# Mamba selective-scan block between two half-step FP6-quantised feed-forward layers with residuals

A Trainium2 kernel in raw Bass, and a series of changes to it. Each change is traced through the code, then its result is given.

The kernel handles 16 blocks of 512 tokens. `walk` runs every engine through 64 slots per block, in which the scan of block b overlaps the front end of block b+1 (first feed-forward layer, second norm, in-projection, convolution) and the back end of block b-1 (out-projection, second feed-forward layer, store). SP issues all DMAs, Pool forms bx, u and the inverse roots, ScalarE evaluates activations and evacuates PSUM, TensorE does matmuls and transposes, and VectorE does the scan, the normalisation with quantisation and the gates. Work on 128-token tiles is placed at fixed slots by `tile_starting`. Semaphores with counts computed from block, tile or channel numbers order the engines' work in the walk, and `mid.x` and `mid.xn` borrow the storage of `w_in[1]` and `conv_in` while those are idle.

## The inputs

The reference program's inputs, by name, type and shape:

~~~text
L0_attn_x: float32 [4, 2048, 512]
L0_attn_norm_w: float32 [512]
L0_attn_W_in: float32 [512, 2048]
L0_attn_conv_w: float32 [1024, 1, 4]
L0_attn_conv_b: float32 [1024]
L0_attn_W_x: float32 [1024, 33]
L0_attn_w_dt: float32 [1024]
L0_attn_b_dt: float32 [1024]
L0_attn_A_log: float32 [1024, 16]
L0_attn_D_param: float32 [1024]
L0_attn_W_out: float32 [1024, 512]
L0_ffn_weight: float32 [512, 512]
L0_ffn_bias: float32 [512]
~~~

## The kernel

This version passes the check below.

~~~python
from contextlib import ExitStack
from types import SimpleNamespace
import concourse.bass as bass
from concourse import mybir
B_SZ, T_LEN, DM, DI, NS, DCONV = 4, 2048, 512, 1024, 16, 4
P = 128
BT = 512
BLOCKS = B_SZ * T_LEN // BT
TILES = BT // P
KM = DM // P
CH = DI // P
NP = 1 + 2 * NS
PAIRS = NS // 2
SLOTS = CH * PAIRS
UNITS = 2 * SLOTS
RING = 4
QB = 32
NQ = DM // QB
FP6_MAX = 7.5
LN_EPS, RMS_EPS, Q_EPS = 1e-5, 1e-6, 1e-30
GRID_MAGIC = 1.5 * 2.0 ** 20
EXPONENT = 0x7F800000
X_LOAD, X_STATS, X_RSTD, X_QUANT, X_TRANS, X_EVAC, X_FFN, X_RES, X_RSTD2, X_NORM2, X_TRANS2, X_EVAC2 = (
    0, 2, 3, 4, 5, 6, 7, 8, 9, 10, 11, 12)
PRE_STEP = 5
W_SLOT = (0, 27)
X_SLOT = [28, 31, 35, 38, 42, 45, 49, 52]
PROJ_SLOT, PROJ_EVAC, PARAM_SLOT, DT_SLOT = 56, 57, 57, 60
Y_LOAD, Y_OUT, Y_RES, Y_RSTD, Y_QUANT, Y_TRANS, Y_EVAC, Y_FFN, Y_LAST, Y_STORE = 0, 2, 4, 5, 6, 7, 8, 9, 10, 11
POST_STEP = 8
(STATS, MOMENTS, NORMED, ABSMAX, SCALE, RSCALE, SCALED, EXPS, MAGIC, ROUND1, ROUND2, DEQUANT,
 RESIDUAL) = range(1, 14)
PRE_DVE = DEQUANT
RESIDUAL2, STATS2, MOMENTS2, NORMED2, RMSED = range(1, 6)
MID_DVE = RMSED
POST_DVE = RESIDUAL + 1
VAR_EPS, RSTD, BIASED = range(1, 4)
FFN_POOL = BIASED
VAR_EPS2, RSTD2, VAR_RMS, RSTD_RMS, SUMMED = range(1, 6)
MID_POOL = SUMMED
CONV_STEPS = 5
SP_STEPS = 4
def pre_fills():
    f = []
    for j in range(TILES):
        f += [(PRE_STEP * j + X_TRANS, "trans", j), (PRE_STEP * j + X_FFN, "ffn", j),
              (PRE_STEP * j + X_TRANS2, "trans2", j)]
    for c in range(CH):
        f += [(X_SLOT[c], "x", c), (X_SLOT[c] + 2, "z", c)]
    f.append((PROJ_SLOT, "proj", 0))
    return sorted(f)
def build(nc, x_d, norm_w_d, w_in_d, conv_w_d, conv_b_d, w_x_d, w_dt_d, b_dt_d, a_log_d, d_d, w_out_d,
          ffn_w_d, ffn_b_d, out_d):
    f32, u32 = mybir.dt.float32, mybir.dt.uint32
    ALU, ACT, AX = mybir.AluOpType, mybir.ActivationFunctionType, mybir.AxisListType
    ctx = ExitStack()
    with ctx:
        def sb(name, shape, dt=f32):
            return ctx.enter_context(nc.sbuf_tensor(name, shape, dt))
        def sem(name):
            return ctx.enter_context(nc.semaphore(name))
        params_d = nc.dram_tensor("params_d", [NP, BT], f32, kind="Internal").ap()
        skip_d = nc.dram_tensor("skip_d", [2, TILES, P, DM], f32, kind="Internal").ap()
        w_out = sb("w_out", [P, CH, DM])
        ffn_wT = sb("ffn_wT", [P, KM, DM])
        w_x = sb("w_x", [P, CH, NP])
        ident = sb("ident", [P, P])
        half_bias = sb("half_bias", [P, DM])
        neg_a = sb("neg_a", [P, CH, NS])
        norm_w = sb("norm_w", [P, KM])
        conv_w = sb("conv_w", [P, CH, DCONV])
        conv_b = sb("conv_b", [P, CH])
        w_dt = sb("w_dt", [P, CH])
        b_dt = sb("b_dt", [P, CH])
        d_par = sb("d_par", [P, CH])
        minus_half = sb("minus_half", [P, 1])
        b_all = sb("b_all", [P, NS, BT])
        c_all = sb("c_all", [P, NS, BT])
        xc = [sb(f"xc{i}", [P, CH, BT]) for i in range(2)]
        zs = [sb(f"zs{i}", [P, CH, BT]) for i in range(2)]
        dt_raw = sb("dt_raw", [P, BT])
        dt = sb("dt", [P, 2, BT])
        dt_pos = sb("dt_pos", [P, BT])
        u = sb("u", [P, 2, BT])
        bx = sb("bx", [P, 2, 2, BT])
        prod = sb("prod", [P, RING, BT])
        state = sb("state", [P, CH * NS])
        states = sb("states", [P, B_SZ, CH * NS])
        w_in = [sb(f"w_in_{i}", [P, KM, P]) for i in "xz"]
        xnT = sb("xnT", [P, KM, BT])
        conv_in = sb("conv_in", [P, BT + DCONV - 1])
        tail = sb("tail", [P, CH, DCONV - 1])
        tails = sb("tails", [P, B_SZ, CH * (DCONV - 1)])
        def ffn_buffers(name, nx):
            return SimpleNamespace(
                x=[sb(f"{name}_x{i}", [P, DM]) for i in range(nx)], l=sb(f"{name}_l", [P, DM]),
                q=sb(f"{name}_q", [P, DM]), qT=sb(f"{name}_qT", [P, KM, P]),
                stats=sb(f"{name}_stats", [P, 6]), mv=sb(f"{name}_mv", [P, 2]), ve=sb(f"{name}_ve", [P, 1]),
                rstd=sb(f"{name}_rstd", [P, 1]), amax=sb(f"{name}_amax", [P, NQ]),
                s=sb(f"{name}_s", [P, NQ]), rs=sb(f"{name}_rs", [P, NQ]),
                dve=sem(f"{name}_dve"), pool=sem(f"{name}_pool"),
                trans=sem(f"{name}_transposed"), qT_ready=sem(f"{name}_qT_ready"),
                ffn=sem(f"{name}_ffn_out"))
        pre = ffn_buffers("pre", 2)
        mid = SimpleNamespace(
            x=w_in[1][:, :, :].rearrange("p k c -> p (k c)"),
            xn=conv_in[:, DCONV - 1:],
            stats=sb("mid_stats", [P, 6]),
            mv=sb("mid_mv", [P, 2]), ve=sb("mid_ve", [P, 1]), rstd=sb("mid_rstd", [P, 1]),
            rrms=sb("mid_rrms", [P, 1]), dve=sem("mid_dve"), pool=sem("mid_pool"))
        post = ffn_buffers("post", 2)
        params = pre.qT[:, :, :].rearrange("p k c -> p (k c)")[0:NP, :]
        hs = ctx.enter_context(nc.psum_tensor("hs", [P, RING, BT], f32))
        ys = ctx.enter_context(nc.psum_tensor("ys", [P, 2, BT], f32))
        pre.bank = ctx.enter_context(nc.psum_tensor("pre_bank", [P, BT], f32))
        post.bank = ctx.enter_context(nc.psum_tensor("post_bank", [P, BT], f32))
        consts_loaded = sem("consts_loaded")
        ffn_w_loaded = sem("ffn_w_loaded")
        x_loaded = [sem(f"x_loaded{i}") for i in range(2)]
        w_in_loaded = [sem(f"w_in_loaded_{i}") for i in "xz"]
        params_stored = sem("params_stored")
        dt_raw_loaded = sem("dt_raw_loaded")
        b_loaded = [sem(f"b_loaded{q}") for q in range(PAIRS)]
        c_loaded = [sem(f"c_loaded{q}") for q in range(PAIRS)]
        skip_stored = sem("skip_stored")
        skip_loaded = [sem(f"skip_loaded{i}") for i in range(2)]
        out_stored = [sem(f"out_stored{i}") for i in range(2)]
        ident_made = sem("ident_made")
        pool_consts = sem("pool_consts")
        set_dve = sem("set_dve")
        set_act = sem("set_act")
        set_pe = sem("set_pe")
        waits_passed = {e.engine: sem(f"waits_passed_{n}")
                        for n, e in (("sp", nc.sync), ("pool", nc.gpsimd), ("dve", nc.vector))}
        trans2 = sem("normed_transposed")
        xnT_ready = sem("xnT_ready")
        x_proj = sem("x_proj")
        z_proj = sem("z_proj")
        proj = sem("ssm_proj")
        conv_in_ready = sem("conv_in_ready")
        conv_dve = sem("conv_dve")
        tail_swap = sem("tail_swap")
        xc_ready = sem("xc_ready")
        zs_ready = sem("zs_ready")
        params_ready = sem("params_ready")
        softplus = sem("softplus")
        dt_ready = sem("dt_ready")
        u_ready = sem("u_ready")
        decay_ready = sem("decay_ready")
        bx_ready = sem("bx_ready")
        scanned = sem("scanned")
        state_kept = sem("state_kept")
        state_swap = sem("state_swap")
        prod_ready = sem("prod_ready")
        summed = sem("summed")
        gate_dve = sem("gate_dve")
        out_proj = sem("out_proj")
        fills = pre_fills()
        def wait(eng, s, value):
            if isinstance(value, int) and value <= 0:
                return
            eng.wait_ge(s, value)
        def wait_by_itself(eng, s, value):
            if isinstance(value, int) and value <= 0:
                return
            eng.wait_ge(s, value)
            eng.sem_inc(waits_passed[eng.engine], 1)
        def tile_starting(m, first, step):
            j, r = divmod(m - first, step)
            return j if r == 0 and 0 <= j < TILES else None
        def per_block(x):
            return x[:, :].rearrange("p (n q) -> p n q", q=QB)
        def spread(s):
            return s[:, :].rearrange("p (n o) -> p n o", o=1).to_broadcast((P, NQ, QB))
        def walk(eng, slot):
            for m in range(SLOTS):
                slot(-1, 1, m, scan=False, pre_on=True, post_on=False)
            for m in range(SLOTS):
                slot(0, 0, m, scan=True, pre_on=True, post_on=False)
            with eng.Fori(0, (BLOCKS - 2) // 2) as pair:
                for half in range(2):
                    for m in range(SLOTS):
                        slot(pair * 2 + (1 + half), 1 - half, m, scan=True, pre_on=True, post_on=True)
            for m in range(SLOTS):
                slot(BLOCKS - 1, 1, m, scan=True, pre_on=False, post_on=True)
            for m in range(SLOTS):
                slot(BLOCKS, 0, m, scan=False, pre_on=False, post_on=True)
        block = ctx.enter_context(nc.Block())
        @block.sync
        def _(sp):
            sp.dma_start(zs[0][:, 0:KM, :], ffn_w_d.rearrange("(r p) k -> p r k", p=P)).then_inc(ffn_w_loaded, 16)
            with nc.allow_non_contiguous_dma(reason="small constants, once"):
                for dst, src in ((neg_a[:, :, :], a_log_d.rearrange("(c p) n -> p c n", p=P)),
                                 (norm_w[:, :], norm_w_d.rearrange("(c p) -> p c", p=P)),
                                 (conv_w[:, :, :], conv_w_d.rearrange("(c p) o k -> p c (o k)", p=P)),
                                 (conv_b[:, :], conv_b_d.rearrange("(c p) -> p c", p=P)),
                                 (w_dt[:, :], w_dt_d.rearrange("(c p) -> p c", p=P)),
                                 (b_dt[:, :], b_dt_d.rearrange("(c p) -> p c", p=P)),
                                 (d_par[:, :], d_d.rearrange("(c p) -> p c", p=P)),
                                 (half_bias[:, :], ffn_b_d.rearrange("(o n) -> o n", o=1).to_broadcast((P, DM))),
                                 (w_x[:, :, :], w_x_d.rearrange("(c p) n -> p c n", p=P)),
                                 (w_out[:, :, :], w_out_d.rearrange("(c p) n -> p c n", p=P))):
                    sp.dma_start(dst, src).then_inc(consts_loaded, 16)
            def slot(b, par, m, scan, pre_on, post_on):
                if pre_on:
                    nb = b + 1
                    j = tile_starting(m, X_LOAD, PRE_STEP)
                    if j is not None:
                        wait_by_itself(sp, mid.dve, (nb * TILES + j - 2) * MID_DVE + RESIDUAL2)
                        sp.dma_start(pre.x[j % 2][:, :], x_d[nb, j * P:(j + 1) * P, :])\
                            .then_inc(x_loaded[j % 2], 16)
                    j = tile_starting(m, X_TRANS2 + 1, PRE_STEP)
                    if j is not None:
                        t = nb * TILES + j
                        wait_by_itself(sp, mid.pool, t * MID_POOL + SUMMED)
                        wait_by_itself(sp, skip_loaded[j % 2], ((nb - 2) * (TILES // 2) + j // 2 + 1) * 16)
                        sp.dma_start(skip_d[1 - par, j], pre.l[:, :]).then_inc(skip_stored, 16)
                    for c in range(CH):
                        for i in range(2):
                            if m == (W_SLOT[i] if c == 0 else X_SLOT[c - 1] + 2 * i + 1):
                                if i and c == 0:
                                    wait_by_itself(sp, mid.pool, (nb + 1) * TILES * MID_POOL)
                                    wait_by_itself(sp, mid.dve, (nb + 1) * TILES * MID_DVE)
                                wait_by_itself(sp, (x_proj, z_proj)[i], nb * CH + c)
                                sp.dma_start(w_in[i][:, :, :], w_in_d[i * CH + c]).then_inc(w_in_loaded[i], 16)
                    if m == PARAM_SLOT:
                        wait_by_itself(sp, params_ready, nb + 1)
                        for q in range(PAIRS):
                            wait_by_itself(sp, c_loaded[q], nb * 16)
                            wait_by_itself(sp, b_loaded[q], nb * 16)
                        sp.dma_start(params_d, params).then_inc(params_stored, 16)
                        wait_by_itself(sp, params_stored, (nb + 1) * 16)
                        wait_by_itself(sp, softplus, (nb * CH - 1) * SP_STEPS + 2)
                        sp.dma_start(dt_raw[:, :], params_d[0:1, :].to_broadcast((P, BT)))\
                            .then_inc(dt_raw_loaded, 16)
                        for q in range(PAIRS):
                            rows = [params_d[r + 2 * q:r + 2 * q + 2, :].rearrange("(o a) t -> o a t", o=1)
                                    .to_broadcast((P, 2, BT)) for r in (1, 1 + NS)]
                            wait_by_itself(sp, bx_ready, nb * SLOTS - PAIRS + q + 1)
                            sp.dma_start(b_all[:, 2 * q:2 * q + 2, :], rows[0]).then_inc(b_loaded[q], 16)
                            wait_by_itself(sp, prod_ready, nb * UNITS - NS + 2 * q + 2)
                            sp.dma_start(c_all[:, 2 * q:2 * q + 2, :], rows[1]).then_inc(c_loaded[q], 16)
                if post_on:
                    pb = b - 1
                    j = tile_starting(m, Y_LOAD, POST_STEP)
                    if j is not None:
                        t = pb * TILES + j
                        wait_by_itself(sp, skip_stored, (t + 1) * 16)
                        wait_by_itself(sp, out_stored[j % 2], (pb * (TILES // 2) + j // 2) * 16)
                        sp.dma_start(post.x[j % 2][:, :], skip_d[1 - par, j])\
                            .then_inc(skip_loaded[j % 2], 16)
                    j = tile_starting(m, Y_LAST, POST_STEP)
                    if j is not None:
                        wait_by_itself(sp, post.dve, (pb * TILES + j) * POST_DVE + 1 + RESIDUAL)
                        sp.dma_start(out_d[pb, j * P:(j + 1) * P, :], post.x[j % 2][:, :])\
                            .then_inc(out_stored[j % 2], 16)
            walk(sp, slot)
            for i in range(2):
                sp.wait_ge(out_stored[i], BLOCKS * TILES // 2 * 16)
        @block.gpsimd
        def _(pool):
            pool.memset(ident[:, :], 0.0).then_inc(ident_made, 1)
            pool.wait_ge(ident_made, 1)
            pool.affine_select(out=ident[:, :], in_=ident[:, :], compare_op=ALU.not_equal, fill=1.0,
                               base=0, pattern=[[-1, P]], channel_multiplier=1).then_inc(ident_made, 1)
            pool.memset(minus_half[:, :], -0.5).then_inc(pool_consts, 1)
            pool.wait_ge(consts_loaded, 10 * 16)
            pool.tensor_scalar(half_bias[:, :], half_bias[:, :], 0.5, None, ALU.mult).then_inc(pool_consts, 1)
            pool.wait_ge(pool_consts, 2)
            def inverse_root(f, steps, t, first, scale, eps, out, moments):
                wait_by_itself(pool, f.dve, moments)
                wait_by_itself(pool, f.pool, t * steps + first - 1)
                pool.tensor_scalar(f.ve[:, :], f.mv[:, 1:2], scale, eps, ALU.mult, ALU.add).then_inc(f.pool, 1)
                pool.wait_ge(f.pool, t * steps + first)
                pool.tensor_tensor(out[:, :], f.ve[:, :], minus_half[:, :], ALU.pow).then_inc(f.pool, 1)
            def slot(b, par, m, scan, pre_on, post_on):
                if scan:
                    k, q = divmod(m, PAIRS)
                    g = b * CH + k
                    n2 = b * SLOTS + m
                    if q == 0:
                        pool.wait_ge(u_ready, g + 1)
                    wait(pool, b_loaded[q], (b + 1) * 16)
                    wait(pool, scanned, 2 * n2 - 2)
                    pool.tensor_tensor(bx[:, m % 2, :, :],
                                       u[:, k % 2, :].rearrange("p (o t) -> p o t", o=1).to_broadcast((P, 2, BT)),
                                       b_all[:, 2 * q:2 * q + 2, :], ALU.mult).then_inc(bx_ready, 1)
                    if q == 6 and k < CH - 1:
                        make_u(g + 1, (k + 1) % 2, xc[par][:, k + 1, :])
                if pre_on:
                    nb = b + 1
                    j = tile_starting(m, X_RSTD, PRE_STEP)
                    if j is not None:
                        t = nb * TILES + j
                        inverse_root(pre, FFN_POOL, t, VAR_EPS, 1.0, LN_EPS, pre.rstd, t * PRE_DVE + MOMENTS)
                    j = tile_starting(m, X_TRANS, PRE_STEP)
                    if j is not None:
                        t = nb * TILES + j
                        pool.wait_ge(pre.dve, t * PRE_DVE + NORMED)
                        pool.tensor_add(pre.x[j % 2][:, :], pre.x[j % 2][:, :], half_bias[:, :])\
                            .then_inc(pre.pool, 1)
                    j = tile_starting(m, X_RSTD2, PRE_STEP)
                    if j is not None:
                        t = nb * TILES + j
                        inverse_root(mid, MID_POOL, t, VAR_EPS2, 1.0, LN_EPS, mid.rstd, t * MID_DVE + MOMENTS2)
                        inverse_root(mid, MID_POOL, t, VAR_RMS, 1.0 + RMS_EPS, RMS_EPS * LN_EPS, mid.rrms,
                                     t * MID_DVE + MOMENTS2)
                    j = tile_starting(m, X_TRANS2, PRE_STEP)
                    if j is not None:
                        t = nb * TILES + j
                        pool.wait_ge(mid.dve, t * MID_DVE + NORMED2)
                        pool.tensor_add(pre.l[:, :], pre.l[:, :], mid.x[:, :]).then_inc(mid.pool, 1)
                    if m == SLOTS - 1:
                        make_u(nb * CH, 0, xc[1 - par][:, 0, :])
                if post_on:
                    pb = b - 1
                    j = tile_starting(m, Y_RSTD, POST_STEP)
                    if j is not None:
                        t = pb * TILES + j
                        inverse_root(post, FFN_POOL, t, VAR_EPS, 1.0, LN_EPS, post.rstd,
                                     t * POST_DVE + 1 + MOMENTS)
                    j = tile_starting(m, Y_TRANS, POST_STEP)
                    if j is not None:
                        t = pb * TILES + j
                        pool.wait_ge(post.dve, t * POST_DVE + 1 + NORMED)
                        pool.tensor_add(post.x[j % 2][:, :], post.x[j % 2][:, :], half_bias[:, :])\
                            .then_inc(post.pool, 1)
            def make_u(g, p, x):
                wait(pool, dt_ready, g + 1)
                wait(pool, xc_ready, g + 1)
                wait(pool, bx_ready, (g - 1) * PAIRS)
                pool.tensor_tensor(u[:, p, :], dt[:, p, :], x, ALU.mult).then_inc(u_ready, 1)
            walk(pool, slot)
        @block.scalar
        def _(act):
            act.wait_ge(consts_loaded, 10 * 16)
            act.activation(neg_a[:, :, :], neg_a[:, :, :], ACT.Exp).then_inc(set_act, 1)
            act.wait_ge(set_act, 1)
            act.activation(neg_a[:, :, :], neg_a[:, :, :], ACT.Copy, scale=-1.0).then_inc(set_act, 1)
            act.wait_ge(set_act, 2)
            for r in range(KM):
                act.wait_ge(set_pe, r + 1)
                act.activation(ffn_wT[:, r, :], hs[:, r, :], ACT.Copy).then_inc(set_act, 1)
            def evacuate(f, t, fills_before):
                act.wait_ge(f.trans, t + 1)
                wait(act, f.ffn, t)
                if f is pre and fills_before is not None:
                    wait(act, params_stored, fills_before)
                act.activation(f.qT[:, :, :].rearrange("p k c -> p (k c)"), f.bank[:, :], ACT.Copy)\
                    .then_inc(f.qT_ready, 1)
            def softplus_step(g, p, c, step, b):
                base = g * SP_STEPS
                if step == 1:
                    wait(act, dt_raw_loaded, (b + 1) * 16)
                    wait(act, u_ready, g - 1)
                    wait(act, decay_ready, (g - 1) * NS)
                    act.activation(dt[:, p, :], dt_raw[:, :], ACT.Abs, scale=w_dt[:, c:c + 1],
                                   bias=b_dt[:, c:c + 1]).then_inc(softplus, 1)
                elif step == 2:
                    wait(act, dt_ready, g)
                    act.activation(dt_pos[:, :], dt_raw[:, :], ACT.Relu, scale=w_dt[:, c:c + 1],
                                   bias=b_dt[:, c:c + 1]).then_inc(softplus, 1)
                elif step == 3:
                    wait(act, softplus, base + 1)
                    act.activation(dt[:, p, :], dt[:, p, :], ACT.Exp, scale=-1.0).then_inc(softplus, 1)
                else:
                    wait(act, softplus, base + 3)
                    act.activation(dt[:, p, :], dt[:, p, :], ACT.Ln, bias=1.0).then_inc(softplus, 1)
            def slot(b, par, m, scan, pre_on, post_on):
                if scan:
                    k, q = divmod(m, PAIRS)
                    g = b * CH + k
                    if q == 0:
                        act.wait_ge(dt_ready, g + 1)
                    for h in range(2):
                        n = b * UNITS + 2 * m + h
                        wait(act, prod_ready, n - RING + 1)
                        if h == 0:
                            wait(act, state_kept, b * SLOTS + m - RING // 2 + 1)
                        act.activation(hs[:, (2 * m + h) % RING, :], dt[:, k % 2, :], ACT.Exp,
                                       scale=neg_a[:, k, 2 * q + h:2 * q + h + 1]).then_inc(decay_ready, 1)
                    if k < CH - 1 and q in (2, 3, 4):
                        for step in {2: (1, 2), 3: (3,), 4: (4,)}[q]:
                            softplus_step(g + 1, (k + 1) % 2, k + 1, step, b)
                if pre_on:
                    nb = b + 1
                    j = tile_starting(m, X_EVAC, PRE_STEP)
                    if j is not None:
                        evacuate(pre, nb * TILES + j, nb * 16)
                    j = tile_starting(m, X_EVAC2, PRE_STEP)
                    if j is not None:
                        act.wait_ge(trans2, nb * TILES + j + 1)
                        wait(act, z_proj, nb * CH)
                        for kk in range(KM):
                            ins = act.activation(xnT[:, kk, j * P:(j + 1) * P], pre.bank[:, kk * P:(kk + 1) * P],
                                                 ACT.Copy, scale=norm_w[:, kk:kk + 1])
                        ins.then_inc(xnT_ready, 1)
                    for c in range(CH):
                        g = nb * CH + c
                        if m == X_SLOT[c] + 1:
                            act.wait_ge(x_proj, g + 1)
                            wait(act, conv_dve, g * CONV_STEPS)
                            act.activation(conv_in[:, DCONV - 1:], pre.bank[:, :], ACT.Copy)
                            wait(act, gate_dve, (g - 2 * CH + 1) * 2)
                            act.activation(xc[1 - par][:, c, :], pre.bank[:, :], ACT.Identity,
                                           scale=conv_w[:, c, DCONV - 1:DCONV], bias=conv_b[:, c:c + 1])\
                                .then_inc(conv_in_ready, 1)
                        if m == X_SLOT[c] + 3:
                            act.wait_ge(z_proj, g + 1)
                            wait(act, out_proj, (nb - 1) * TILES)
                            act.activation(zs[1 - par][:, c, :], pre.bank[:, :], ACT.Silu).then_inc(zs_ready, 1)
                            act.wait_ge(conv_dve, (g + 1) * CONV_STEPS)
                            act.activation(xc[1 - par][:, c, :], xc[1 - par][:, c, :], ACT.Silu)\
                                .then_inc(xc_ready, 1)
                    if m == PROJ_EVAC:
                        act.wait_ge(proj, nb + 1)
                        act.wait_ge(pre.ffn, (nb + 1) * TILES)
                        act.activation(params, pre.bank[0:NP, :], ACT.Copy).then_inc(params_ready, 1)
                    if m in (DT_SLOT, DT_SLOT + 1):
                        for step in ((1, 2), (3, 4))[m - DT_SLOT]:
                            softplus_step(nb * CH, 0, 0, step, nb)
                if post_on:
                    j = tile_starting(m, Y_EVAC, POST_STEP)
                    if j is not None:
                        evacuate(post, (b - 1) * TILES + j, None)
            walk(act, slot)
        @block.tensor
        def _(pe):
            pe.wait_ge(ident_made, 2)
            pe.wait_ge(consts_loaded, 10 * 16)
            pe.wait_ge(set_dve, SET_READY)
            for kk in range(KM):
                for r in range(KM):
                    ins = pe.transpose(hs[:, kk, r * P:(r + 1) * P], xc[0][:, r, kk * P:(kk + 1) * P], ident[:, :])
                ins.then_inc(set_pe, 1)
            pe.wait_ge(set_act, 2 + KM)
            def transposes(bank, src, done):
                for kk in range(KM):
                    ins = pe.transpose(bank[:, kk * P:(kk + 1) * P], src[:, kk * P:(kk + 1) * P], ident[:, :])
                ins.then_inc(done, 1)
            def ffn(f, t):
                pe.wait_ge(f.qT_ready, t + 1)
                for kk in range(KM):
                    ins = pe.matmul(f.bank[:, :], f.qT[:, kk, :], ffn_wT[:, kk, :], start=kk == 0, stop=kk == KM - 1)
                ins.then_inc(f.ffn, 1)
            def bank_read(nb, fill):
                i = fills.index(fill)
                if i == 0:
                    kind, c, nb = "proj", 0, nb - 1
                else:
                    _, kind, c = fills[i - 1]
                t, g = nb * TILES + c, nb * CH + c
                s, value = {"trans": (pre.qT_ready, t + 1), "ffn": (mid.dve, t * MID_DVE + RESIDUAL2),
                            "trans2": (xnT_ready, t + 1), "x": (conv_in_ready, g + 1), "z": (zs_ready, g + 1),
                            "proj": (params_ready, nb + 1)}[kind]
                wait(pe, s, value)
            def add_unit(b, par, unit):
                k, i = divmod(unit % UNITS, NS)
                n = b * UNITS + unit
                if i == 0:
                    wait(pe, gate_dve, (b * CH + k - 1) * 2 - 1)
                pe.wait_ge(prod_ready, n + 1)
                pe.matmul(ys[:, k % 2, :], ident[:, :], prod[:, unit % RING, :], start=i == 0, stop=i == NS - 1)\
                    .then_inc(summed, 1)
            def slot(b, par, m, scan, pre_on, post_on):
                if scan:
                    for h in range(2):
                        if m or h or post_on:
                            add_unit(b, par, 2 * m + h - 1)
                elif post_on and m == 0:
                    add_unit(b, par, -1)
                if pre_on:
                    nb = b + 1
                    for fill in fills:
                        if fill[0] != m:
                            continue
                        _, kind, c = fill
                        bank_read(nb, fill)
                        t, g = nb * TILES + c, nb * CH + c
                        if kind == "trans":
                            pe.wait_ge(pre.dve, t * PRE_DVE + DEQUANT)
                            transposes(pre.bank, pre.q, pre.trans)
                        elif kind == "ffn":
                            ffn(pre, t)
                        elif kind == "trans2":
                            pe.wait_ge(mid.dve, t * MID_DVE + RMSED)
                            transposes(pre.bank, mid.xn, trans2)
                        elif kind in "xz":
                            i = "xz".index(kind)
                            pe.wait_ge(w_in_loaded[i], (g + 1) * 16)
                            pe.wait_ge(xnT_ready, (nb + 1) * TILES)
                            for kk in range(KM):
                                ins = pe.matmul(pre.bank[:, :], w_in[i][:, kk, :], xnT[:, kk, :],
                                                start=kk == 0, stop=kk == KM - 1)
                            ins.then_inc((x_proj, z_proj)[i], 1)
                        else:
                            pe.wait_ge(xc_ready, (nb + 1) * CH)
                            for c in range(CH):
                                ins = pe.matmul(pre.bank[0:NP, :], w_x[:, c, :], xc[1 - par][:, c, :],
                                                start=c == 0, stop=c == CH - 1)
                            ins.then_inc(proj, 1)
                if post_on:
                    pb = b - 1
                    j = tile_starting(m, Y_OUT, POST_STEP)
                    if j is not None:
                        t = pb * TILES + j
                        pe.wait_ge(gate_dve, (pb + 1) * CH * 2)
                        wait(pe, post.dve, (t - 1) * POST_DVE + 1 + RESIDUAL)
                        for c in range(CH):
                            ins = pe.matmul(post.bank[:, :], zs[1 - par][:, c, j * P:(j + 1) * P], w_out[:, c, :],
                                            start=c == 0, stop=c == CH - 1)
                        ins.then_inc(out_proj, 1)
                    j = tile_starting(m, Y_TRANS, POST_STEP)
                    if j is not None:
                        pe.wait_ge(post.dve, (pb * TILES + j) * POST_DVE + 1 + DEQUANT)
                        transposes(post.bank, post.q, post.trans)
                    j = tile_starting(m, Y_FFN, POST_STEP)
                    if j is not None:
                        ffn(post, pb * TILES + j)
            walk(pe, slot)
        @block.vector
        def _(dve):
            dve.memset(state[:, :], 0.0)
            dve.memset(states[:, :, :], 0.0)
            dve.memset(tail[:, :, :], 0.0)
            dve.memset(tails[:, :, :], 0.0).then_inc(set_dve, 1)
            w, q, magic, step, tie = (zs[0][:, 0:KM, :], xc[0][:, 0:KM, :], xc[1][:, 0:KM, :],
                                      xc[1][:, KM:, :], zs[1][:, 0:KM, :])
            w4, q4 = (v.rearrange("p r (n q) -> p (r n) q", q=QB) for v in (w, q))
            amax, scale, rscale = (zs[1][:, KM, i * KM * NQ:(i + 1) * KM * NQ] for i in range(3))
            def bc(v):
                return v.rearrange("p (n o) -> p n o", o=1).to_broadcast((P, KM * NQ, QB))
            done = [1]
            def chain(ins):
                ins.then_inc(set_dve, 1)
                done[0] += 1
                dve.wait_ge(set_dve, done[0])
            dve.wait_ge(set_dve, 1)
            dve.wait_ge(ffn_w_loaded, 16)
            chain(dve.tensor_reduce(amax, w4, AX.X, ALU.max, apply_absolute_value=True))
            chain(dve.tensor_scalar(scale, amax, 1.0 / FP6_MAX, Q_EPS, ALU.mult, ALU.max))
            chain(dve.reciprocal(rscale, scale))
            chain(dve.tensor_tensor(q4, w4, bc(rscale), ALU.mult))
            chain(dve.tensor_scalar(magic.bitcast(u32), q.bitcast(u32), EXPONENT, None, ALU.bitwise_and))
            chain(dve.tensor_scalar(step, magic, 1.0, 0.125, ALU.max, ALU.mult))
            chain(dve.tensor_scalar(magic, step, 8.0 * GRID_MAGIC, None, ALU.mult))
            chain(dve.tensor_tensor(tie, q, magic, ALU.add))
            chain(dve.tensor_tensor(tie, tie, magic, ALU.subtract))
            chain(dve.tensor_tensor(magic, tie, q, ALU.subtract))
            chain(dve.scalar_tensor_tensor(out=magic, in0=magic, scalar=2.0, in1=step, op0=ALU.mult,
                                           op1=ALU.is_equal))
            chain(dve.tensor_tensor(magic, magic, step, ALU.mult))
            chain(dve.tensor_tensor(q, tie, magic, ALU.subtract))
            chain(dve.tensor_tensor(q4, q4, bc(scale), ALU.mult))
            assert done[0] == SET_READY
            dve.wait_ge(set_act, 2 + KM)
            dve.wait_ge(pool_consts, 2)
            def normalise(f, base, x):
                def wait_step(s):
                    dve.wait_ge(f.dve, base + s)
                dve.tensor_scalar(f.l[:, :], x[:, :], f.mv[:, 0:1], f.rstd[:, 0:1], ALU.subtract, ALU.mult)\
                    .then_inc(f.dve, 1)
                yield
                wait_step(NORMED)
                dve.tensor_reduce(f.amax[:, :], per_block(f.l), AX.X, ALU.max, apply_absolute_value=True)\
                    .then_inc(f.dve, 1)
                yield
                wait_step(ABSMAX)
                dve.tensor_scalar(f.s[:, :], f.amax[:, :], 1.0 / FP6_MAX, Q_EPS, ALU.mult, ALU.max).then_inc(f.dve, 1)
                yield
                wait_step(SCALE)
                dve.reciprocal(f.rs[:, :], f.s[:, :]).then_inc(f.dve, 1)
                yield
                wait_step(RSCALE)
                dve.tensor_tensor(per_block(f.q), per_block(f.l), spread(f.rs), ALU.mult).then_inc(f.dve, 1)
                yield
                wait_step(SCALED)
                dve.tensor_scalar(f.l[:, :].bitcast(u32), f.q[:, :].bitcast(u32), EXPONENT, None, ALU.bitwise_and)\
                    .then_inc(f.dve, 1)
                yield
                wait_step(EXPS)
                dve.tensor_scalar(f.l[:, :], f.l[:, :], 1.0, GRID_MAGIC, ALU.max, ALU.mult).then_inc(f.dve, 1)
                yield
                wait_step(MAGIC)
                dve.tensor_tensor(f.q[:, :], f.q[:, :], f.l[:, :], ALU.add).then_inc(f.dve, 1)
                yield
                wait_step(ROUND1)
                dve.tensor_tensor(f.q[:, :], f.q[:, :], f.l[:, :], ALU.subtract).then_inc(f.dve, 1)
                yield
                wait_step(ROUND2)
                dve.tensor_tensor(per_block(f.q), per_block(f.q), spread(f.s), ALU.mult).then_inc(f.dve, 1)
                yield
            def moments(f, x, base, step):
                dve.bn_stats(f.stats[:, :], x[:, :]).then_inc(f.dve, 1)
                yield
                wait_by_itself(dve, f.dve, base + step)
                dve.bn_aggr(f.mv[:, :], f.stats[:, :]).then_inc(f.dve, 1)
                yield
            def ffn_residual(f, t, x, out, done):
                dve.wait_ge(f.ffn, t + 1)
                dve.wait_ge(f.pool, t * FFN_POOL + BIASED)
                dve.scalar_tensor_tensor(out=out[:, :], in0=f.bank[:, :], scalar=0.5, in1=x[:, :], op0=ALU.mult,
                                         op1=ALU.add).then_inc(done, 1)
                yield
            def pre_steps(nb, par, m):
                j = tile_starting(m, X_STATS, PRE_STEP)
                if j is not None:
                    base = (nb * TILES + j) * PRE_DVE
                    tile_of_buffer = nb * (TILES // 2) + j // 2
                    dve.wait_ge(x_loaded[j % 2], (tile_of_buffer + 1) * 16)
                    wait(dve, pre.dve, base)
                    yield from moments(pre, pre.x[j % 2], base, STATS)
                j = tile_starting(m, X_QUANT, PRE_STEP)
                if j is not None:
                    t = nb * TILES + j
                    dve.wait_ge(pre.pool, t * FFN_POOL + RSTD)
                    wait(dve, pre.trans, t)
                    wait(dve, skip_stored, (t - 1) * 16)
                    yield from normalise(pre, t * PRE_DVE, pre.x[j % 2])
                j = tile_starting(m, X_RES, PRE_STEP)
                if j is not None:
                    t = nb * TILES + j
                    base = t * MID_DVE
                    wait(dve, mid.pool, t * MID_POOL)
                    wait(dve, z_proj, nb * CH)
                    yield from ffn_residual(pre, t, pre.x[j % 2], mid.x, mid.dve)
                    dve.wait_ge(mid.dve, base + RESIDUAL2)
                    yield from moments(mid, mid.x, base, STATS2)
                j = tile_starting(m, X_NORM2, PRE_STEP)
                if j is not None:
                    t = nb * TILES + j
                    base = t * MID_DVE
                    dve.wait_ge(mid.pool, t * MID_POOL + RSTD_RMS)
                    wait(dve, skip_stored, t * 16)
                    wait(dve, pre.dve, (t + (j < TILES - 1)) * PRE_DVE + PRE_DVE)
                    dve.tensor_scalar(pre.l[:, :], mid.x[:, :], mid.mv[:, 0:1], mid.rstd[:, 0:1], ALU.subtract,
                                      ALU.mult).then_inc(mid.dve, 1)
                    yield
                    wait(dve, trans2, t)
                    wait(dve, conv_dve, nb * CH * CONV_STEPS)
                    dve.tensor_scalar(mid.xn[:, :], mid.x[:, :], mid.mv[:, 0:1], mid.rrms[:, 0:1], ALU.subtract,
                                      ALU.mult).then_inc(mid.dve, 1)
                    yield
                if m == X_SLOT[0] and not (isinstance(nb, int) and nb == 0):
                    flat = tail[:, :, :].rearrange("p c k -> p (c k)")
                    wait_by_itself(dve, conv_dve, nb * CH * CONV_STEPS)
                    dve.tensor_copy(tails[:, (nb - 1) % B_SZ, :], flat).then_inc(tail_swap, 1)
                    yield
                    wait_by_itself(dve, tail_swap, nb * 2 - 1)
                    dve.tensor_copy(flat, tails[:, nb % B_SZ, :]).then_inc(tail_swap, 1)
                    yield
                for c in range(CH):
                    if m != X_SLOT[c] + 2:
                        continue
                    base = (nb * CH + c) * CONV_STEPS
                    y = xc[par][:, c, :]
                    def tap(i):
                        return dve.scalar_tensor_tensor(out=y, in0=conv_in[:, i:i + BT], scalar=conv_w[:, c, i:i + 1],
                                                        in1=y, op0=ALU.mult, op1=ALU.add)
                    dve.wait_ge(conv_in_ready, nb * CH + c + 1)
                    wait(dve, tail_swap, nb * 2)
                    dve.tensor_copy(conv_in[:, 0:DCONV - 1], tail[:, c, :]).then_inc(conv_dve, 1)
                    yield
                    dve.wait_ge(conv_dve, base + 1)
                    tap(2).then_inc(conv_dve, 1)
                    yield
                    dve.tensor_copy(tail[:, c, :], conv_in[:, BT:]).then_inc(conv_dve, 1)
                    yield
                    dve.wait_ge(conv_dve, base + 2)
                    tap(1).then_inc(conv_dve, 1)
                    yield
                    dve.wait_ge(conv_dve, base + 4)
                    tap(0).then_inc(conv_dve, 1)
                    yield
                if m == DT_SLOT + 2:
                    yield from add_dt(nb * CH, 0)
            def post_steps(pb, par, m):
                j = tile_starting(m, Y_RES, POST_STEP)
                if j is not None:
                    t = pb * TILES + j
                    base = t * POST_DVE
                    dve.wait_ge(out_proj, t + 1)
                    dve.wait_ge(skip_loaded[j % 2], (pb * (TILES // 2) + j // 2 + 1) * 16)
                    x = post.x[j % 2]
                    dve.tensor_tensor(x[:, :], post.bank[:, :], x[:, :], ALU.add).then_inc(post.dve, 1)
                    yield
                    dve.wait_ge(post.dve, base + 1)
                    yield from moments(post, x, base + 1, STATS)
                j = tile_starting(m, Y_QUANT, POST_STEP)
                if j is not None:
                    t = pb * TILES + j
                    dve.wait_ge(post.pool, t * FFN_POOL + RSTD)
                    wait(dve, post.trans, t)
                    yield from normalise(post, t * POST_DVE + 1, post.x[j % 2])
                j = tile_starting(m, Y_LAST, POST_STEP)
                if j is not None:
                    t = pb * TILES + j
                    yield from ffn_residual(post, t, post.x[j % 2], post.x[j % 2], post.dve)
            def add_dt(g, p):
                dve.wait_ge(softplus, (g + 1) * SP_STEPS)
                dve.tensor_tensor(dt[:, p, :], dt[:, p, :], dt_pos[:, :], ALU.add).then_inc(dt_ready, 1)
                yield
            def gate(g, k, par):
                y, x, z = ys[:, k % 2, :], xc[par][:, k, :], zs[par][:, k, :]
                dve.wait_ge(summed, (g + 1) * NS)
                dve.wait_ge(xc_ready, g + 1)
                dve.scalar_tensor_tensor(out=x, in0=x, scalar=d_par[:, k:k + 1], in1=y, op0=ALU.mult,
                                         op1=ALU.add).then_inc(gate_dve, 1)
                yield
                dve.wait_ge(gate_dve, 2 * g + 1)
                dve.wait_ge(zs_ready, g + 1)
                dve.tensor_tensor(z, x, z, ALU.mult).then_inc(gate_dve, 1)
                yield
            def scan_steps(b, par, m, before):
                k, q = divmod(m, PAIRS)
                if q == 1 and (k or before):
                    if k:
                        yield from gate(b * CH + k - 1, k - 1, par)
                    else:
                        yield from gate(b * CH - 1, CH - 1, 1 - par)
                if q == 5 and k < CH - 1:
                    yield from add_dt(b * CH + k + 1, (k + 1) % 2)
            def product(b, unit):
                i = unit % NS
                n = b * UNITS + unit
                dve.wait_ge(scanned, n + 1)
                wait(dve, summed, n - RING + 1)
                if unit >= 0:
                    wait(dve, c_loaded[i // 2], (b + 1) * 16)
                dve.tensor_tensor(prod[:, unit % RING, :], hs[:, unit % RING, :], c_all[:, i, :], ALU.mult)\
                    .then_inc(prod_ready, 1)
            def slot(b, par, m, scan, pre_on, post_on):
                side = [scan_steps(b, par, m, post_on)] if scan else []
                side += [pre_steps(b + 1, 1 - par, m)] if pre_on else []
                side += [post_steps(b - 1, 1 - par, m)] if post_on else []
                def one_more():
                    while side:
                        s = side.pop(0)
                        if next(s, side) is not side:
                            side.append(s)
                            return
                if scan:
                    k, q = divmod(m, PAIRS)
                    if m == 0 and post_on:
                        wait_by_itself(dve, state_kept, b * SLOTS)
                        dve.tensor_copy(states[:, (b - 1) % B_SZ, :], state[:, :]).then_inc(state_swap, 1)
                        wait_by_itself(dve, state_swap, b * 2 - 1)
                        dve.tensor_copy(state[:, :], states[:, b % B_SZ, :]).then_inc(state_swap, 1)
                        dve.wait_ge(state_swap, b * 2)
                    for h in range(2):
                        unit = 2 * m + h
                        i = 2 * q + h
                        dve.wait_ge(decay_ready, b * UNITS + unit + 1)
                        if h == 0:
                            dve.wait_ge(bx_ready, b * SLOTS + m + 1)
                        dve.tensor_tensor_scan(hs[:, unit % RING, :], hs[:, unit % RING, :], bx[:, m % 2, h, :],
                                               state[:, k * NS + i:k * NS + i + 1], ALU.mult, ALU.add)\
                            .then_inc(scanned, 1)
                        one_more()
                        if unit or post_on:
                            product(b, unit - 1)
                        one_more()
                    dve.wait_ge(scanned, b * UNITS + 2 * m + 2)
                    dve.tensor_copy(state[:, k * NS + 2 * q:k * NS + 2 * q + 2],
                                    hs[:, 2 * m % RING:2 * m % RING + 2, BT - 1]).then_inc(state_kept, 1)
                elif post_on and m == 0:
                    product(b, -1)
                elif post_on and m == 1:
                    side.append(gate(b * CH - 1, CH - 1, 1 - par))
                while side:
                    one_more()
            walk(dve, slot)
SET_READY = 15
_INS = ["L0_attn_x", "L0_attn_norm_w", "L0_attn_W_in", "L0_attn_conv_w", "L0_attn_conv_b", "L0_attn_W_x",
        "L0_attn_w_dt", "L0_attn_b_dt", "L0_attn_A_log", "L0_attn_D_param", "L0_attn_W_out",
        "L0_ffn_weight", "L0_ffn_bias"]
def kernel(**inputs):
    import numpy as np
    import concourse.bacc as bacc
    from concourse.bass_utils import run_bass_kernel_spmd
    nc = bacc.Bacc("TRN2", target_bir_lowering=False, num_devices=1, dynamic_dma_scratch_size=1024)
    per_seq = T_LEN // BT
    arrays, args = {}, []
    for name in _INS:
        a = np.ascontiguousarray(inputs[name])
        if name == "L0_attn_x":
            a = np.ascontiguousarray(a.reshape(B_SZ, per_seq, BT, DM).transpose(1, 0, 2, 3)).reshape(BLOCKS, BT, DM)
        if name == "L0_attn_W_in":
            a = np.ascontiguousarray(a.reshape(KM, P, 2 * CH, P).transpose(2, 1, 0, 3))
        arrays[f"in_{name}"] = a
        args.append(nc.dram_tensor(f"in_{name}", a.shape, mybir.dt.from_np(a.dtype), kind="ExternalInput").ap())
    out = nc.dram_tensor("out_dram", (BLOCKS, BT, DM), mybir.dt.float32, kind="ExternalOutput").ap()
    build(nc, *args, out)
    r = run_bass_kernel_spmd(nc, [arrays], core_ids=[0])
    y = r.results[0]["out_dram"]
    return np.ascontiguousarray(y.reshape(per_seq, B_SZ, BT, DM).transpose(1, 0, 2, 3)).reshape(B_SZ, T_LEN, DM)
~~~

## The check

Each version is built for the chip and then run in the instruction-level simulator with its race detector on. The run must end, and the outputs must be finite and agree with the reference within bounds. A version can fail by a data race (a PSUM bank conflict among them), a semaphore race, a deadlock, NaN or inf, wrong values, a read of memory that it has not written, or a refusal by the build. The simulator fills memory that was never written with NaN and refuses most reads of bytes that still belong to an earlier tile.

## Change 1, to the kernel above

~~~diff
--- before.py
+++ after.py
@@ -103,9 +103,7 @@
                 ffn=sem(f"{name}_ffn_out"))
         pre = ffn_buffers("pre", 2)
         mid = SimpleNamespace(
-            x=w_in[1][:, :, :].rearrange("p k c -> p (k c)"),
-            xn=conv_in[:, DCONV - 1:],
-            stats=sb("mid_stats", [P, 6]),
+            x=sb("mid_x", [P, DM]), xn=sb("mid_xn", [P, DM]), stats=sb("mid_stats", [P, 6]),
             mv=sb("mid_mv", [P, 2]), ve=sb("mid_ve", [P, 1]), rstd=sb("mid_rstd", [P, 1]),
             rrms=sb("mid_rrms", [P, 1]), dve=sem("mid_dve"), pool=sem("mid_pool"))
         post = ffn_buffers("post", 2)
~~~

The change gives mid.x and mid.xn SBUF tensors of their own, where they had been views of w_in[1] and conv_in. Two things are to be checked: whether all SBUF tensors, with the two new [P, DM] ones and the DMA scratch, fit in a partition, and whether the waits kept around mid.x and mid.xn order every write and read of the new tensors.

The SBUF page of the Trainium skill gives 224 KiB per partition on trn2, which is 229,376 bytes. From `w_out` to `tails` the tensors take 206,112 bytes: `b_all`, `c_all`, `xc` and `zs` 131,072, `w_out` 16,384, `ffn_wT`, `xnT`, `bx` and `prod` 32,768, the rest 25,888. `pre` adds 10,472. `mid` now adds 4,096 for `mid_x` and `mid_xn` plus 44, reaching 220,724.

`post` then takes 4,096 for its two `x` buffers and 2,048 for `l`, reaching 226,868. With `dynamic_dma_scratch_size=1024` that is 227,892, which leaves 1,484 bytes before any padding. The next tensor, `post_q`, is [P, 512] in float32 and needs 2,048.

The waits are in order. `wait(dve, mid.pool, t * MID_POOL)` keeps the `mid.x` write behind Pool's read for the previous tile, and `wait(dve, trans2, t)` keeps the `mid.xn` write behind the transposes. The build nevertheless has no room for `post_q`, so the allocation is refused.

Verdict: the build refuses it.

Result: the version was refused by the build.

~~~text
AssertionError: ran out of SBUF while allocating tensor post_q (dt.float32[128, 512]); need 2048B, have 1056B (base=228288, top=229344)
  line 791, in kernel: build(nc, *args, out)
  line 109, in build: post = ffn_buffers("post", 2)
  line 97, in ffn_buffers: q=sb(f"{name}_q", [P, DM]), qT=sb(f"{name}_qT", [P, KM, P]),
  line 59, in sb: return ctx.enter_context(nc.sbuf_tensor(name, shape, dt))
~~~

## Change 2, to the kernel above

~~~diff
--- before.py
+++ after.py
@@ -305,7 +305,7 @@
                         inverse_root(mid, MID_POOL, t, VAR_EPS2, 1.0, LN_EPS, mid.rstd, t * MID_DVE + MOMENTS2)
                         inverse_root(mid, MID_POOL, t, VAR_RMS, 1.0 + RMS_EPS, RMS_EPS * LN_EPS, mid.rrms,
                                      t * MID_DVE + MOMENTS2)
-                    j = tile_starting(m, X_TRANS2, PRE_STEP)
+                    j = tile_starting(m, X_EVAC2, PRE_STEP)
                     if j is not None:
                         t = nb * TILES + j
                         pool.wait_ge(mid.dve, t * MID_DVE + NORMED2)
@@ -631,7 +631,6 @@
                     t = nb * TILES + j
                     base = t * MID_DVE
                     dve.wait_ge(mid.pool, t * MID_POOL + RSTD_RMS)
-                    wait(dve, skip_stored, t * 16)
                     wait(dve, pre.dve, (t + (j < TILES - 1)) * PRE_DVE + PRE_DVE)
                     dve.tensor_scalar(pre.l[:, :], mid.x[:, :], mid.mv[:, 0:1], mid.rstd[:, 0:1], ALU.subtract,
                                       ALU.mult).then_inc(mid.dve, 1)
~~~

The change moves the Pool engine's add into pre.l from the X_TRANS2 slot to the X_EVAC2 slot and drops the Vector engine's skip_stored wait in the X_NORM2 step. Two things are to be checked: whether the previous tile's store from pre.l has completed before X_NORM2 rewrites pre.l, for every j, and whether every wait on mid.pool can still be met with the add one slot later.

VectorE rewrites `pre.l` for tile t in X_NORM2 at slot 5j + 10. For j above 0, SP issues the previous tile's store from `pre.l` at slot 5j + 7, and only `skip_stored` reports that store's end. The wait left on VectorE is X_QUANT's `wait(dve, skip_stored, (t - 1) * 16)`, which covers stores through t - 2. For j = 0, 1, 2 the quantisation of t + 1 at slot 5j + 9 comes first and waits for t * 16, covering store t - 1.

For j = 3 the next quantisation lies in the next walk. The last one passed is tile t's own at slot 19, so at slot 25 the store issued at slot 22 is not covered. `pre.dve` counts VectorE's own steps, and Pool, which raises `mid.pool`, never waits on `skip_stored`.

Pool's add, now at slot 5j + 12, itself waits only for NORMED2 from slot 5j + 10. The SP store in slot 5j + 12 and X_RES in slot 5j + 13 can both be met. The unordered write of `pre.l` over a live store is a data race.

Verdict: it fails with a data race.

Result: the version failed with a data race.

~~~text
RaceCondition: Single-core race (core 0)
WRITE(pre_l) without proper synchronization with prior op READ(pre_l) that updates skip_stored to 48, but this WRITE only waited on skip_stored >= 32. The prior op is SDMA packets on HWDGE queue of SP (qSPDynamicHW) engines 0,1,2,3,4,5,6,7,8,9,10,11,12,13,14,15 (#18 on engine 0).
Prior Instruction I-80 :  SP DMACopy out=[dt.float32@skip_d_set+131072:[[512, 128], [1, 512]]] in=[dt.float32@pre_l_set:[[512, 128], [1, 512]]] queue=qSPDynamicHW mode=Copy oob_is_err=True cce_op=AluOpType.bypass single_packet=False ant_dge_precooked=True  update:S[skip_stored]+=16
[cut]
~~~

## Change 3, to the kernel above

~~~diff
--- before.py
+++ after.py
@@ -123,7 +123,7 @@
         b_loaded = [sem(f"b_loaded{q}") for q in range(PAIRS)]
         c_loaded = [sem(f"c_loaded{q}") for q in range(PAIRS)]
         skip_stored = sem("skip_stored")
-        skip_loaded = [sem(f"skip_loaded{i}") for i in range(2)]
+        skip_loaded = sem("skip_loaded")
         out_stored = [sem(f"out_stored{i}") for i in range(2)]
         ident_made = sem("ident_made")
         pool_consts = sem("pool_consts")
@@ -213,7 +213,7 @@
                     if j is not None:
                         t = nb * TILES + j
                         wait_by_itself(sp, mid.pool, t * MID_POOL + SUMMED)
-                        wait_by_itself(sp, skip_loaded[j % 2], ((nb - 2) * (TILES // 2) + j // 2 + 1) * 16)
+                        wait_by_itself(sp, skip_loaded, (t - 2 * TILES + 1) * 16)
                         sp.dma_start(skip_d[1 - par, j], pre.l[:, :]).then_inc(skip_stored, 16)
                     for c in range(CH):
                         for i in range(2):
@@ -247,8 +247,7 @@
                         t = pb * TILES + j
                         wait_by_itself(sp, skip_stored, (t + 1) * 16)
                         wait_by_itself(sp, out_stored[j % 2], (pb * (TILES // 2) + j // 2) * 16)
-                        sp.dma_start(post.x[j % 2][:, :], skip_d[1 - par, j])\
-                            .then_inc(skip_loaded[j % 2], 16)
+                        sp.dma_start(post.x[j % 2][:, :], skip_d[1 - par, j]).then_inc(skip_loaded, 16)
                     j = tile_starting(m, Y_LAST, POST_STEP)
                     if j is not None:
                         wait_by_itself(sp, post.dve, (pb * TILES + j) * POST_DVE + 1 + RESIDUAL)
@@ -680,7 +679,7 @@
                     t = pb * TILES + j
                     base = t * POST_DVE
                     dve.wait_ge(out_proj, t + 1)
-                    dve.wait_ge(skip_loaded[j % 2], (pb * (TILES // 2) + j // 2 + 1) * 16)
+                    dve.wait_ge(skip_loaded, (t + 1) * 16)
                     x = post.x[j % 2]
                     dve.tensor_tensor(x[:, :], post.bank[:, :], x[:, :], ALU.add).then_inc(post.dve, 1)
                     yield
~~~

The change replaces the two skip_loaded semaphores, one per post.x buffer, with a single one that counts every skip load by tile. Two things are to be checked: whether skip_loaded at (t + 1) * 16 means that tile t's own load into post.x has landed, and whether the store into skip_d[1 - par, j] starts only after the load that last read that slot has completed.

SP issues skip loads at slot 8j, and VectorE waits for tile t's load in Y_RES at slot 8j + 4. For j = 0 and j = 1 the wait on `out_stored[j % 2]` asks for pb * 2 * 16 in both cases, counts from earlier blocks. Between the two loads SP otherwise waits only on `mid.dve` in X_LOAD at slot 5 and on `skip_stored` for tile j = 1, both for tiles of earlier walks. Nothing holds the second load until Y_RES has used the first, so both can be in flight.

Both now raise one `skip_loaded`. The DMA page of the Trainium skill says up to 16 engines each post +1 independently, so early increments of a later DMA can fill an earlier one's count. `dve.wait_ge(skip_loaded, (t + 1) * 16)` can therefore pass with part of tile t's load missing.

The store's wait, `(t - 2 * TILES + 1) * 16`, has the same fault for j = 0 at slot 12, after both loads. It is met later: that store first needs SUMMED, hence NORMED2 from VectorE's slot 10, behind Y_RES in slot 4. The VectorE wait is the semaphore race.

Verdict: it fails with a semaphore race.

Result: the version failed with a semaphore race.

~~~text
SemaphoreRace: DVE (I-11832) waits for semaphore $137 skip_loaded >= 16, which can be met by SP (I-360) (incremented it to 16) and also by SP (I-382) (incremented it to 32): on hardware the wait may pass after either.
~~~

## Change 4, to the kernel above

~~~diff
--- before.py
+++ after.py
@@ -269,7 +269,6 @@
             pool.wait_ge(pool_consts, 2)
             def inverse_root(f, steps, t, first, scale, eps, out, moments):
                 wait_by_itself(pool, f.dve, moments)
-                wait_by_itself(pool, f.pool, t * steps + first - 1)
                 pool.tensor_scalar(f.ve[:, :], f.mv[:, 1:2], scale, eps, ALU.mult, ALU.add).then_inc(f.pool, 1)
                 pool.wait_ge(f.pool, t * steps + first)
                 pool.tensor_tensor(out[:, :], f.ve[:, :], minus_half[:, :], ALU.pow).then_inc(f.pool, 1)
~~~

The change removes from inverse_root the wait on f.pool that stood before the tensor_scalar writing f.ve. Two things are to be checked: whether the preceding pow has finished reading f.ve when the tensor_scalar rewrites it, in both mid calls as well as in pre and post, and whether the remaining wait on f.pool still means that f.ve is written before the pow reads it.

In `pre`, the tensor_scalar for tile t waits for MOMENTS. VectorE issues that step after X_QUANT of t - 1, which waited on `pre.pool` for RSTD, so the earlier pow is done. In `post`, Y_RES of t follows Y_QUANT of t - 1 in the same way. The first `mid` call waits for MOMENTS2 of t, issued after X_NORM2 of t - 1 had waited for RSTD_RMS.

The second `mid` call comes straight after the first and waits for the same `t * MID_DVE + MOMENTS2`, already reached. No wait asks for RSTD2, so its tensor_scalar rewrites `mid.ve` with no completion wait on the pow that reads it. The GPSIMD page of the Trainium skill has each core finish its share before its next instruction, and both ops keep a partition on one core, so a chip would not be harmed; the race detector still requires the wait.

The remaining `pool.wait_ge(f.pool, t * steps + first)` is sound. Only Pool raises `mid.pool`, and t * 5 + 3 needs all three increments. The rewrite of `mid.ve` is reported as a data race.

Verdict: it fails with a data race.

Result: the version failed with a data race.

~~~text
RaceCondition: Single-core race (core 0)
WRITE(mid_ve) without proper synchronization with prior op READ(mid_ve) which is Pool instruction #16, but this WRITE is only synchronized with Pool instructions through #15.
Prior Instruction I-1189 :  PL TensorTensor wait:S[mid_pool]>=1 out=[dt.float32@mid_rstd_set:[[1, 128], [1, 1]]] in=[dt.float32@mid_ve_set:[[1, 128], [1, 1]], dt.float32@minus_half_set:[[1, 128], [1, 1]]] op=AluOpType.pow  update:S[mid_pool]++1
[cut]
~~~

## Change 5, to the kernel above

~~~diff
--- before.py
+++ after.py
@@ -305,7 +305,7 @@
                         inverse_root(mid, MID_POOL, t, VAR_EPS2, 1.0, LN_EPS, mid.rstd, t * MID_DVE + MOMENTS2)
                         inverse_root(mid, MID_POOL, t, VAR_RMS, 1.0 + RMS_EPS, RMS_EPS * LN_EPS, mid.rrms,
                                      t * MID_DVE + MOMENTS2)
-                    j = tile_starting(m, X_TRANS2, PRE_STEP)
+                    j = tile_starting(m, X_EVAC2, PRE_STEP)
                     if j is not None:
                         t = nb * TILES + j
                         pool.wait_ge(mid.dve, t * MID_DVE + NORMED2)
@@ -622,7 +622,6 @@
                     t = nb * TILES + j
                     base = t * MID_DVE
                     wait(dve, mid.pool, t * MID_POOL)
-                    wait(dve, z_proj, nb * CH)
                     yield from ffn_residual(pre, t, pre.x[j % 2], mid.x, mid.dve)
                     dve.wait_ge(mid.dve, base + RESIDUAL2)
                     yield from moments(mid, mid.x, base, STATS2)
~~~

The change moves the Pool engine's add into pre.l to the X_EVAC2 slot and drops the Vector engine's z_proj wait before ffn_residual writes mid.x. Two things are to be checked: whether the previous block's z matmuls have finished reading w_in[1] when mid.x is written over it, and whether the waits on mid.pool by the SP store and the X_RES step can be met after the move.

The previous block's last z matmul reads `w_in[1]` at slot 54 of the preceding walk. In slot 55 ScalarE runs `act.wait_ge(z_proj, g + 1)` with g = (nb - 1) * 8 + 7, that is, for nb * 8. Its four softplus steps for g = (nb - 1) * 8 stand after that, in slots 60 and 61. VectorE's `add_dt` in slot 62 waits for `(g + 1) * SP_STEPS` with g = (nb - 1) * 8, a count that needs those four increments. So VectorE passes slot 62 only after all eight z matmuls have completed, and X_RES writes `mid.x` in slot 5j + 8 of the next walk. Block 0 has no earlier z matmul.

Pool's add gives the fifth `mid.pool` increment, SUMMED, now in slot 5j + 12. It needs NORMED2, which VectorE produces in slot 5j + 10. SP's store in slot 5j + 12 asks for t * 5 + 5 and X_RES of t + 1 in slot 5j + 13 asks for (t + 1) * 5, the same count. Pool issues the add behind its bx product, which needs scans through slot 5j + 10 and a `b_all` load issued in the walk before, and for j = 2 also behind u, whose latest need is `dt_ready` from VectorE's slot 21, so no circle forms.

Verdict: it passes the check.

Result: the version passed the check.
